# Splitting the crossbar transposes of x between the Sync and Scalar queues in the expert-MLP and rotation pipeline

A Trainium2 kernel in raw Bass, reviewed for correctness before it was run.

## The reference

~~~python
import numpy as np
import jax
import jax.numpy as jnp
def _softmax(x, axis=-1):
    return jax.nn.softmax(x, axis=axis)
def _gelu(x):
    return jax.nn.gelu(x, approximate=True)
def _silu(x):
    return jax.nn.silu(x)
def _sigmoid(x):
    return jax.nn.sigmoid(x)
def _layernorm(x, axis=-1, eps=1e-05):
    m = jnp.mean(x, axis=axis, keepdims=True)
    v = jnp.var(x, axis=axis, keepdims=True)
    return (x - m) / jnp.sqrt(v + eps)
def _scatter_add(tgt, idx, src, axis=0):
    return tgt.at[idx].add(src)
def _segment_sum(src, seg, n):
    return jax.ops.segment_sum(src, seg, n)
kernel_name = 'mk_cond_seq_d2_seqx_r2_309a82'
def setup_inputs(seed: int=0):
    np.random.seed(seed)
    _w = jnp.asarray
    def _rec_inputs():
        import jax
        import jax.numpy as jnp
        _rk = jax.random.key(seed)
        x = -0.0002928 + 1 * jax.random.normal(jax.random.fold_in(_rk, 1), (128, 128, 512), jnp.float32)
        _lenS = 128 - jax.random.randint(jax.random.fold_in(_rk, 7), (128,), 0, max(1, 128 // 4) + 1, jnp.int32)
        _lenS2 = 128 - jax.random.randint(jax.random.fold_in(_rk, 8), (128,), 0, max(1, 128 // 4) + 1, jnp.int32)
        itok_B_0_7 = jax.random.randint(jax.random.fold_in(_rk, 11), (128,), 0, 8, jnp.int32)
        condB_theta = jax.random.uniform(jax.random.fold_in(_rk, 12), (128,), jnp.float32, 0.0, 0.983423)
        condB_phi = jax.random.uniform(jax.random.fold_in(_rk, 13), (128,), jnp.float32, 0.0, 0.961312)
        return (x, itok_B_0_7, condB_theta, condB_phi)
    x, itok_B_0_7, condB_theta, condB_phi = _rec_inputs()
    def _L0_cond_setup():
        import jax, jax.numpy as jnp
        import numpy as np
        E, H, I = (8, 512, 2048)
        B, S = (4, 512)
        LN_EPS = 1e-12
        key = jax.random.key(seed)
        ks = jax.random.split(key, 8)
        x = jax.random.normal(ks[0], (B, S, H), dtype=jnp.float32)
        expert_idx = jax.random.randint(ks[1], (B,), 0, E, dtype=jnp.int64)
        Wi = jax.random.normal(ks[2], (E, H, I), dtype=jnp.float32) * 0.02
        bi = jnp.zeros((E, I), dtype=jnp.float32)
        Wo = jax.random.normal(ks[3], (E, I, H), dtype=jnp.float32) * 0.02
        bo = jnp.zeros((E, H), dtype=jnp.float32)
        gamma = jnp.ones((E, H), dtype=jnp.float32)
        beta = jnp.zeros((E, H), dtype=jnp.float32)
        return {'input_tensor': x, 'expert_idx': expert_idx, 'Wi': Wi, 'bi': bi, 'Wo': Wo, 'bo': bo, 'gamma': gamma, 'beta': beta}
    _L0_cond_all = _L0_cond_setup()
    _L0_cond_in = {k: v for k, v in _L0_cond_all.items() if k in ('Wi', 'bi', 'Wo', 'bo', 'gamma', 'beta')}
    del _L0_cond_all
    def _L1_cond_setup():
        import jax, jax.numpy as jnp
        import numpy as np
        key = jax.random.key(seed)
        k1, k2, k3 = jax.random.split(key, 3)
        B, N, D = (16, 2048, 512)
        embeddings = jax.random.normal(k1, (B, N, D), dtype=jnp.float32)
        theta = jax.random.uniform(k2, (B,), dtype=jnp.float32)
        phi = jax.random.uniform(k3, (B,), dtype=jnp.float32)
        return {'embeddings': embeddings, 'theta': theta, 'phi': phi}
    _L1_cond_all = _L1_cond_setup()
    _L1_cond_in = {k: v for k, v in _L1_cond_all.items() if k in ()}
    del _L1_cond_all
    return {'x': x, 'itok_B_0_7': itok_B_0_7, 'condB_theta': condB_theta, 'condB_phi': condB_phi, 'L0_cond_Wi': _L0_cond_in['Wi'], 'L0_cond_bi': _L0_cond_in['bi'], 'L0_cond_Wo': _L0_cond_in['Wo'], 'L0_cond_bo': _L0_cond_in['bo'], 'L0_cond_gamma': _L0_cond_in['gamma'], 'L0_cond_beta': _L0_cond_in['beta']}
def reference(x, itok_B_0_7, condB_theta, condB_phi, L0_cond_Wi, L0_cond_bi, L0_cond_Wo, L0_cond_bo, L0_cond_gamma, L0_cond_beta):
    import jax
    import jax.numpy as jnp
    def _L0_cond_ref(input_tensor, expert_idx, Wi, bi, Wo, bo, gamma, beta):
        import jax, jax.numpy as jnp
        import numpy as np
        E, H, I = (8, 512, 2048)
        B, S = (4, 512)
        LN_EPS = 1e-12
        Wi_b = Wi[expert_idx]
        bi_b = bi[expert_idx]
        Wo_b = Wo[expert_idx]
        bo_b = bo[expert_idx]
        g_b = gamma[expert_idx]
        be_b = beta[expert_idx]
        h = jax.nn.gelu(jnp.einsum('bsh,bhi->bsi', input_tensor, Wi_b) + bi_b[:, None, :], approximate=False)
        o = jnp.einsum('bsi,bih->bsh', h, Wo_b) + bo_b[:, None, :]
        r = o + input_tensor
        mu = jnp.mean(r, axis=-1, keepdims=True)
        var = jnp.mean(jnp.square(r - mu), axis=-1, keepdims=True)
        y = (r - mu) * jax.lax.rsqrt(var + LN_EPS)
        return y * g_b[:, None, :] + be_b[:, None, :]
    def _L1_cond_ref(embeddings, theta, phi):
        import jax, jax.numpy as jnp
        import numpy as np
        B, N, D = embeddings.shape
        e = embeddings.reshape(B, N, D // 4, 4)
        ct = jnp.cos(theta)[:, None, None]
        st = jnp.sin(theta)[:, None, None]
        cp = jnp.cos(phi)[:, None, None]
        sp = jnp.sin(phi)[:, None, None]
        x0, x1, x2, x3 = (e[..., 0], e[..., 1], e[..., 2], e[..., 3])
        out = jnp.stack([x0 * ct + x1 * st, -x0 * st + x1 * ct, x2 * cp + x3 * sp, -x2 * sp + x3 * cp], axis=-1)
        return out.reshape(B, N, D)
    x = _L0_cond_ref(x, itok_B_0_7, L0_cond_Wi, L0_cond_bi, L0_cond_Wo, L0_cond_bo, L0_cond_gamma, L0_cond_beta)
    x = _L1_cond_ref(x, condB_theta, condB_phi)
    return x
_drawn_inputs = setup_inputs
def setup_inputs(seed=0):
    import zlib
    import numpy as np
    out = dict(_drawn_inputs(seed))
    spreads = {'L0_cond_bi': (0.0, 0.1),
     'L0_cond_bo': (0.0, 0.1),
     'L0_cond_gamma': (1.0, 0.2),
     'L0_cond_beta': (0.0, 0.1)}
    factors = {}
    for name, (base, spread) in spreads.items():
        noise = np.random.default_rng([zlib.crc32(name.encode()), seed]).standard_normal(out[name].shape)
        drawn = base * np.exp(spread * noise) if base else spread * noise
        out[name] = jnp.asarray(drawn.astype(out[name].dtype))
    for name, factor in factors.items():
        out[name] = (out[name] * factor).astype(out[name].dtype)
    return out
~~~

## The kernel before

This version passed the check below.

~~~python
import concourse.bass as bass
from concourse import mybir
from contextlib import ExitStack
F32 = mybir.dt.float32
F16 = mybir.dt.float16
I32 = mybir.dt.int32
ALU = mybir.AluOpType
ACT = mybir.ActivationFunctionType
AX = mybir.AxisListType
ADD_LANES = bass.bass_isa.ReduceOp.add
P = 128
BANK = 512
LN_EPS = 1e-12
EXP1 = 1 << 23
EXP2 = 1 << 24
SCALE, INVERSE, BOUND = 204, 50, 65
SCALE_F, INVERSE_F = 268, -14
TWO_PI_PARTS = (6.28125, 0.0019350051879882812, 3.0199159819567e-07)
TO_INTEGER = 1.5 * 2.0 ** 23
BELOW_PI = 3.1415925
class Steps:
    def __init__(self, engine, sem):
        self.engine, self.sem, self.n = engine, sem, 0
    def step(self, ins):
        ins.then_inc(self.sem, 1)
        self.n += 1
        self.engine.wait_ge(self.sem, self.n)
    def clear(self):
        self.engine.sem_clear(self.sem)
        self.n = 0
def expert_mlp_rotate_kernel(nc, x, itok, theta, phi, Wi, bi, Wo, bo, gamma, beta, out):
    S, T, H = x.shape
    E, _, I = Wi.shape
    KH, KI = H // P, I // P
    NB = I // BANK
    GC = KI // NB
    Q = 4
    QN = H * I // P // Q
    XB = 5
    assert T == P and S == P and H == BANK and E % 2 == 0 and NB == Q == KH
    ctx = ExitStack()
    with ctx:
        def sb(name, shape, dt=F32):
            return ctx.enter_context(nc.sbuf_tensor(name, shape, dt))
        def pb(name, shape, dt=F32):
            return ctx.enter_context(nc.psum_tensor(name, shape, dt))
        def sem(name):
            return ctx.enter_context(nc.semaphore(name))
        wi16 = sb("wi16", [P, 2, 2, KH, I], F16)
        wo16 = sb("wo16", [P, 2, 2, KI, H], F16)
        staged = sb("staged", [P, 2, QN])
        bi_all = sb("bi_all", [P, 2, I])
        bgb_all = sb("bgb_all", [P, 2, 3, H])
        h16 = sb("h16", [P, NB, 2, BANK], F16)
        hT16 = sb("hT16", [P, 2, NB, 2, GC, P], F16)
        xbuf = sb("xbuf", [P, XB, H])
        x16 = sb("x16", [P, 2, H], F16)
        xT16 = sb("xT16", [P, 2, 2, KH, P], F16)
        y = sb("y", [P, H])
        rot = sb("rot", [P, S, 6])
        tab = sb("tab", [1, 3 * S + 2 * E + 1], I32)
        BATCH, RANK, BUF, EXPERT, BEFORE = 0, S, 2 * S, 3 * S, 3 * S + E
        tok = sb("tok", [P, 7])
        SS, SX, ZS, TM, TB = (tok[:, j:j + 1] for j in range(5))
        HSCALE = [tok[:, j:j + 1] for j in (5, 6)]
        inv = sb("inv", [P, XB, 2])
        ISX, ISH = range(2)
        ex = sb("ex", [P, 2, 4])
        IWI, AWI, NBI, IWO = range(4)
        wscale = sb("wscale", [P, 2])
        ln = sb("ln", [P, 16])
        consts = sb("consts", [P, 6], I32)
        pool_s = sb("pool_s", [P, 4])
        boot_ss = sb("boot_ss", [P, 2 * Q + 3])
        ones_m = sb("ones_m", [P, P])
        spare = sb("spare", [P, 1])
        z_ps = pb("z_ps", [P, NB, BANK])
        o_ps = pb("o_ps", [P, 2, BANK])
        r_ps = pb("r_ps", [P, H])
        boot_ps = pb("boot_ps", [P, BANK])
        hid = hT16[:, 0].rearrange("p n a c t -> p (n a c t)").bitcast(F32)
        keys_i = hid[:, 0:129].bitcast(I32)
        iota_i = hid[:, 132:261].bitcast(I32)
        keys_e = hid[:, 264:393]
        keys_k = hid[:, 396:525]
        iota_f = hid[:, 528:657]
        less = hid[:, 660:788]
        onehot = hid[:, 792:920]
        onehot_r = hid[:, 924:924 + E]
        after_r = hid[:, 940:940 + E + 1]
        ones = hid[:, 960:961]
        cols = hid[:, 964:980]
        angle = hid[:, 980:1010]
        spread = hid[:, 1024:1024 + 4 * P]
        s_idx = sem("s_idx")
        s_angin = sem("s_angin")
        s_iota = sem("s_iota")
        s_pool = sem("s_pool")
        s_dve = sem("s_dve")
        s_act = sem("s_act")
        s_ang = sem("s_ang")
        s_sin = sem("s_sin")
        s_less = sem("s_less")
        s_rankp = sem("s_rankp")
        s_onehot = sem("s_onehot")
        s_tabp = sem("s_tabp")
        s_tables = sem("s_tables")
        s_braw = [sem(f"s_braw{i}") for i in range(2 * Q)]
        s_bsq = sem("s_bsq")
        s_bsqb = sem("s_bsqb")
        s_bsqd = sem("s_bsqd")
        s_bsum = sem("s_bsum")
        s_bscale = sem("s_bscale")
        s_bhi = sem("s_bhi")
        s_blo = sem("s_blo")
        s_bias = [sem(f"s_bias{i}") for i in range(2)]
        s_bgb = [sem(f"s_bgb{i}") for i in range(2)]
        s_bbias = sem("s_bbias")
        s_bbgb = sem("s_bbgb")
        s_stage = [sem(f"s_stage{i}") for i in range(2)]
        s_wi = sem("s_wi")
        s_wo = sem("s_wo")
        s_x = [sem(f"s_x{i}") for i in range(2)]
        s_y = sem("s_y")
        s_sq = sem("s_sq")
        s_sx = sem("s_sx")
        s_xT = sem("s_xT")
        s_xhi = sem("s_xhi")
        s_xlo = sem("s_xlo")
        s_g1 = sem("s_g1")
        s_z = sem("s_z")
        s_free = sem("s_free")
        s_gelu = sem("s_gelu")
        s_hT = [sem(f"s_hT{i}") for i in range(NB)]
        s_hhi = sem("s_hhi")
        s_hlo = [sem(f"s_hlo{i}") for i in range(NB)]
        s_g2 = sem("s_g2")
        s_res = sem("s_res")
        s_ln = sem("s_ln")
        s_turn = sem("s_turn")
        s_done = sem("s_done")
        block = ctx.enter_context(nc.Block())
        def slot_value(engine, table, s, top, least=0):
            return engine.value_load(tab[0:1, bass.ds(s + table, 1)], min_val=least, max_val=top)
        def pipeline(engine, iteration):
            iteration(1, 1)
            iteration(2, 0)
            with engine.Fori(0, (S - 8) // 4) as i:
                for j in range(4):
                    iteration(i * 4 + (3 + j), (1 + j) % 2, True)
            for s in range(3 + (S - 8) // 4 * 4, S + 2):
                iteration(s, s % 2)
        def there(s, d, inner):
            return inner or 0 <= s + d < S
        def wi_quarter(e, q):
            return Wi[bass.ds(e, 1), q * P:(q + 1) * P, :].rearrange("e p n -> p (e n)")
        def wo_quarter(e, q):
            rows = slice(q * GC * P, (q + 1) * GC * P)
            return Wo[bass.ds(e, 1), rows, :].rearrange("e (c p) n -> p (e c) n", p=P)
        def by_rows(region):
            return region.rearrange("p (c n) -> p c n", n=H)
        def load_bi(queue, e, b, landed):
            queue.dma_start(bi_all[:, b, :], bi[bass.ds(e, 1), :].broadcast_to([P, I])).then_inc(landed, 16)
        def load_bgb(queue, e, b, landed):
            for j, v in enumerate((bo, gamma, beta)):
                queue.dma_start(bgb_all[:, b, j, :], v[bass.ds(e, 1), :].broadcast_to([P, H])).then_inc(landed, 16)
        @block.sync
        def _(sp):
            sp.dma_start(keys_i[:, 0:S], itok.partition_broadcast(P)).then_inc(s_idx, 16)
            sp.dma_start(keys_i[:, S:S + 1], itok.rearrange("(p o) -> p o", o=1)).then_inc(s_idx, 16)
            sp.dma_start(angle[:, 0:1], theta.rearrange("(p o) -> p o", o=1)).then_inc(s_angin, 16)
            sp.dma_start(angle[:, 1:2], phi.rearrange("(p o) -> p o", o=1)).then_inc(s_angin, 16)
            sp.wait_ge(s_tables, 1)
            e0 = slot_value(sp, EXPERT, 0, E - 1)
            raw = wi16[:, 1].rearrange("p a k n -> p (a k n)").bitcast(F32)
            for q in range(Q):
                sp.dma_start(raw[:, q * QN:(q + 1) * QN], wi_quarter(e0, q)).then_inc(s_braw[q], 16)
            load_bi(sp, e0, 0, s_bbias)
            def transpose_x(k):
                sp.wait_ge(s_xlo, 1)
                sp.sem_clear(s_xlo)
                sp.dma_start_transpose(xT16[:, k].rearrange("p a k t -> p (a k) t"),
                                       x16[:].rearrange("p a n -> p (a n)")).then_inc(s_xT, 16)
            def transpose_h(n, k):
                sp.wait_ge(s_hlo[n], 1)
                sp.sem_clear(s_hlo[n])
                sp.dma_start_transpose(hT16[:, k, n].rearrange("p a c t -> p (a c) t"),
                                       h16[:, n].rearrange("p a t -> p (a t)")).then_inc(s_hT[n], 16)
            def iteration(s, k, inner=False):
                if there(s, 1, inner):
                    transpose_x(1 - k)
                if there(s, 0, inner):
                    for n in range(NB):
                        transpose_h(n, k)
            iteration(-1, 1)
            raw = wo16[:, 1].rearrange("p a k n -> p (a k n)").bitcast(F32)
            for q in range(Q):
                sp.dma_start(by_rows(raw[:, q * QN:(q + 1) * QN]), wo_quarter(e0, q)).then_inc(s_braw[Q + q], 16)
            iteration(0, 0)
            pipeline(sp, iteration)
        @block.gpsimd
        def _(pool):
            g = nc.gpsimd
            chain = Steps(pool, s_pool)
            g.iota(iota_i[:, 0:S], [[1, S]], base=0, channel_multiplier=0)
            g.iota(iota_i[:, S:S + 1], [[1, 1]], base=0, channel_multiplier=1)
            for j, c in enumerate((EXP2, EXP1, SCALE * EXP1, INVERSE * EXP1, (INVERSE + 30) * EXP1,
                                   BOUND * EXP1)):
                g.memset(consts[:, j:j + 1], c)
            g.memset(ones_m[:], 1.0).then_inc(s_iota, 1)
            def scale_of(ss, scale_out, outs, chain):
                c = consts
                chain.step(g.tensor_tensor(pool_s[:, 1:2].bitcast(I32), ss.bitcast(I32), c[:, 0:1], ALU.divide))
                chain.step(g.tensor_tensor(pool_s[:, 2:3].bitcast(I32), pool_s[:, 1:2].bitcast(I32), c[:, 1:2], ALU.mult))
                t = pool_s[:, 2:3].bitcast(I32)
                if scale_out is not None:
                    chain.step(g.tensor_tensor(scale_out.bitcast(I32), c[:, 2:3], t, ALU.subtract))
                for o, j in outs:
                    chain.step(g.tensor_tensor(o.bitcast(I32), t, c[:, j:j + 1], ALU.add))
            def scales(what, ss, b, chain):
                col = lambda k: ex[:, b, k:k + 1]
                if what == "wi":
                    scale_of(ss, wscale[:, 0:1], [(col(IWI), 3), (col(AWI), 4)], chain)
                elif what == "wo":
                    scale_of(ss, wscale[:, 1:2], [(col(IWO), 3)], chain)
                else:
                    scale_of(ss, None, [(col(NBI), 5)], chain)
            PIECE = 512
            def fold(acc):
                w = QN // 2
                while w:
                    chain.step(g.tensor_tensor(acc[:, 0:w], acc[:, 0:w], acc[:, w:2 * w], ALU.add))
                    w //= 2
                return acc[:, 0:1]
            def split(hi, lo, raw, scale):
                chain.step(g.tensor_scalar(hi, raw, scale, 1.0, ALU.mult, ALU.mult))
                chain.step(g.tensor_scalar(raw, raw, scale, 1.0, ALU.mult, ALU.mult))
                chain.step(g.tensor_tensor(lo, raw, hi, ALU.subtract))
            pool.wait_ge(s_tables, 1)
            e0 = slot_value(pool, EXPERT, 0, E - 1)
            pool.wait_ge(s_braw[2 * Q - 1], 16)
            load_bgb(pool, e0, 0, s_bbgb)
            pool.wait_ge(s_blo, 2 * Q)
            g.engine_nop().then_inc(s_wo, 1)
            def rank(r, b):
                chain.clear()
                boot = r == 1
                e = slot_value(pool, EXPERT, r, E - 1)
                before = None if boot else slot_value(pool, BEFORE, r - 1, S, 1)
                def stage(j):
                    m, q = j // (2 * Q), j % Q
                    to = staged[:, j % 2, :]
                    if m == 0:
                        pool.dma_start(to, wi_quarter(e, q)).then_inc(s_stage[j % 2], 16)
                    else:
                        pool.dma_start(by_rows(to), wo_quarter(e, q)).then_inc(s_stage[j % 2], 16)
                def quarter(j):
                    pool.wait_ge(s_stage[j % 2], ((r - 1) * 2 * Q + j // 2 + 1) * 16)
                    return staged[:, j % 2, :]
                def used(j):
                    if j + 2 < 4 * Q:
                        stage(j + 2)
                stage(0)
                stage(1)
                j = 0
                for m, w in enumerate((wi16, wo16)):
                    hi = w[:, b, 0].rearrange("p k n -> p (k n)")
                    lo = w[:, b, 1].rearrange("p k n -> p (k n)")
                    room = lo.bitcast(F32)
                    acc, sq = room[:, 0:QN], room[:, QN:2 * QN]
                    for q in range(Q):
                        raw = quarter(j)
                        if j == 0 and not boot:
                            pool.wait_ge(s_res, before)
                        if j == 2 * Q and not boot:
                            pool.wait_ge(s_ln, before)
                        for at in range(0, QN, PIECE):
                            p = slice(at, at + PIECE)
                            to = (acc if q == 0 else sq)[:, p]
                            chain.step(g.tensor_tensor(to, raw[:, p], raw[:, p], ALU.mult))
                            if q:
                                chain.step(g.tensor_tensor(acc[:, p], acc[:, p], sq[:, p], ALU.add))
                        used(j)
                        if j == 0:
                            load_bi(pool, e, b, s_bias[b])
                        if j == 2 * Q:
                            load_bgb(pool, e, b, s_bgb[b])
                        j += 1
                    fold(acc)
                    chain.step(g.partition_all_reduce(pool_s[:, 0:1], acc[:, 0:1], P, ADD_LANES))
                    scales(("wi", "wo")[m], pool_s[:, 0:1], b, chain)
                    if m == 0:
                        pool.wait_ge(s_bias[b], (r + 1) // 2 * 16)
                        chain.step(g.tensor_tensor(acc, bi_all[:, b, :], bi_all[:, b, :], ALU.mult))
                        fold(acc)
                        scales("bi", acc[:, 0:1], b, chain)
                    for q in range(Q):
                        raw = quarter(j)
                        for at in range(0, QN, PIECE):
                            p, o = slice(at, at + PIECE), slice(q * QN + at, q * QN + at + PIECE)
                            split(hi[:, o], lo[:, o], raw[:, p], wscale[:, m:m + 1])
                        used(j)
                        j += 1
                    if m == 1:
                        pool.wait_ge(s_bgb[b], (r + 1) // 2 * 48)
                    g.engine_nop().then_inc((s_wi, s_wo)[m], 1)
            for r in range(1, E):
                rank(r, r % 2)
        @block.scalar
        def _(act):
            a = nc.scalar
            chain = Steps(act, s_act)
            def load_x(s, k, b):
                act.dma_start(xbuf[:, bass.ds(s % XB, 1), :].rearrange("p a n -> p (a n)"),
                              x[bass.ds(b, 1), :, :].rearrange("a t n -> t (a n)")).then_inc(s_x[k], 16)
            def x_of(s):
                return xbuf[:, bass.ds(s % XB, 1), :].rearrange("p a n -> p (a n)")
            def fetch_x(s, k):
                b = slot_value(act, BATCH, s, S - 1)
                if not isinstance(s, int) or s >= XB:
                    act.wait_ge(s_res, s - XB + 1)
                load_x(s, k, b)
            def sum_x(s, k):
                act.wait_ge(s_x[k], 16)
                act.sem_clear(s_x[k])
                a.activation(boot_ps[:], x_of(s), ACT.Square, accum_out=SS).then_inc(s_sq, 1)
            def hi_x(s):
                act.wait_ge(s_sx, 1)
                act.sem_clear(s_sx)
                a.activation(x16[:, 0, :], x_of(s), ACT.Copy, scale=SX).then_inc(s_xhi, 1)
            def gelu_bank(s, k, n):
                bank = z_ps[:, n, :]
                act.wait_ge(s_z, s * NB + n + 1)
                a.activation(bank, bank, ACT.Gelu).then_inc(s_gelu, 1)
                act.wait_ge(s_gelu, s * NB + n + 1)
                if not isinstance(s, int) or s >= 1:
                    act.wait_ge(s_hT[n], s * 16)
                a.activation(h16[:, n, 0, :], bank, ACT.Copy, scale=HSCALE[k]).then_inc(s_hhi, 1)
            half = lambda ap, j: ap.rearrange("p (d f) -> p d f", f=4)[:, :, 2 * j:2 * j + 2]
            def turn_own(s):
                for j in range(2):
                    last = a.activation(half(y[:], j), half(r_ps[:], j), ACT.Copy,
                                        scale=rot[:, bass.ds(s, 1), j:j + 1].rearrange("p a n -> p (a n)"))
                last.then_inc(s_turn, 1)
            def store(s):
                b = slot_value(act, BATCH, s, S - 1)
                act.wait_ge(s_done, s + 1)
                act.dma_start(out[bass.ds(b, 1), :, :].rearrange("a t n -> t (a n)"), y[:]).then_inc(s_y, 16)
            def iteration(s, k, inner=False):
                ahead, here, last = inner or 3 <= s < S - 1, there(s, 0, inner), there(s, -2, inner)
                if ahead:
                    hi_x(s + 1)
                if there(s, 2, inner) and (inner or s != 1):
                    fetch_x(s + 2, k)
                if there(s, -3, inner):
                    store(s - 3)
                if here:
                    gelu_bank(s, k, 0)
                    gelu_bank(s, k, 1)
                    gelu_bank(s, k, 2)
                if there(s, -3, inner):
                    act.wait_ge(s_y, (s - 2) * 16)
                if inner or 1 <= s < S - 2:
                    act.wait_ge(s_xT, (s + 2) * 16)
                if here:
                    gelu_bank(s, k, 3)
                elif last:
                    act.wait_ge(s_ln, s - 1)
                if last:
                    turn_own(s - 2)
                if there(s, 2, inner) and (inner or s != 1):
                    sum_x(s + 2, k)
            raws = [w[:, 1].rearrange("p a k n -> p (a k n)").bitcast(F32) for w in (wi16, wo16)]
            his = [w[:, 0, 0].rearrange("p k n -> p (k n)") for w in (wi16, wo16)]
            drop = his[1].bitcast(F32)[:, 0:QN]
            def squares(m, q):
                act.wait_ge(s_braw[m * Q + q], 16)
                n = m * Q + q
                chain.step(a.activation(drop, raws[m][:, q * QN:(q + 1) * QN], ACT.Square,
                                        accum_out=boot_ss[:, n:n + 1]))
                a.nop().then_inc(s_bsq, 1)
            def bias_squares():
                act.wait_ge(s_bbias, 16)
                for h in range(2):
                    chain.step(a.activation(drop[:, 0:I // 2], bi_all[:, 0, h * I // 2:(h + 1) * I // 2], ACT.Square,
                                            accum_out=boot_ss[:, 2 * Q + 1 + h:2 * Q + 2 + h]))
                a.nop().then_inc(s_bsqb, 1)
            def hi_parts(m):
                act.wait_ge(s_bscale, m + 1)
                for q in range(Q):
                    c = slice(q * QN, (q + 1) * QN)
                    a.activation(his[m][:, c], raws[m][:, c], ACT.Copy,
                                 scale=wscale[:, m:m + 1]).then_inc(s_bhi, 1)
            act.wait_ge(s_tables, 1)
            load_x(0, 0, slot_value(act, BATCH, 0, S - 1))
            act.wait_ge(s_ang, 1)
            a.activation(angle[:, 20:24], angle[:, 16:20], ACT.Sin).then_inc(s_sin, 1)
            a.activation(spare[:], angle[:, 16:17], ACT.Gelu)
            squares(0, 0)
            act.wait_ge(s_tables, 2)
            sum_x(0, 0)
            squares(0, 1)
            fetch_x(1, 1)
            hi_x(0)
            squares(0, 2)
            squares(0, 3)
            sum_x(1, 1)
            hi_parts(0)
            bias_squares()
            act.wait_ge(s_xT, 16)
            hi_x(1)
            for q in range(Q - 1):
                squares(1, q)
            iteration(0, 0)
            fetch_x(3, 1)
            act.wait_ge(s_xT, 32)
            hi_x(2)
            hi_parts(1)
            sum_x(3, 1)
            act.wait_ge(s_xT, 48)
            hi_x(3)
            pipeline(act, iteration)
            store(S - 1)
            act.wait_ge(s_y, 16 * S)
        @block.vector
        def _(dve):
            v = nc.vector
            chain = Steps(dve, s_dve)
            step = chain.step
            step(v.memset(ones, 1.0))
            dve.wait_ge(s_idx, 32)
            dve.wait_ge(s_iota, 1)
            step(v.tensor_copy(keys_e, keys_i))
            step(v.tensor_copy(iota_f, iota_i))
            step(v.tensor_scalar(keys_k, keys_e, 0.0, float(E), ALU.is_lt, ALU.mult))
            step(v.tensor_tensor(keys_e, keys_e, keys_k, ALU.add))
            step(v.tensor_scalar(keys_e, keys_e, 0.0, E - 1.0, ALU.max, ALU.min))
            step(v.scalar_tensor_tensor(out=keys_k, in0=keys_e, scalar=float(S), in1=iota_f, op0=ALU.mult, op1=ALU.add))
            least = cols[0:1, 5:7].bitcast(I32)
            step(v.tensor_reduce(cols[0:1, 5:6], keys_k[0:1, 0:S], AX.X, ALU.min))
            step(v.tensor_copy(least[:, 1:2], cols[0:1, 5:6]))
            step(v.tensor_scalar(tab[0:1, EXPERT:EXPERT + 1], least[:, 1:2], S.bit_length() - 1, None, ALU.logical_shift_right))
            v.tensor_scalar(tab[0:1, BATCH:BATCH + 1], least[:, 1:2], S - 1, None, ALU.bitwise_and).then_inc(s_tables, 1)
            dve.wait_ge(s_angin, 32)
            turns, r = angle[:, 4:6], angle[:, 8:10]
            step(v.tensor_scalar(turns, angle[:, 0:2], 1.0 / 6.283185307179586, TO_INTEGER, ALU.mult, ALU.add))
            step(v.tensor_scalar(turns, turns, -TO_INTEGER, None, ALU.add))
            step(v.tensor_copy(r, angle[:, 0:2]))
            for part in TWO_PI_PARTS:
                step(v.scalar_tensor_tensor(out=r, in0=turns, scalar=-part, in1=r, op0=ALU.mult, op1=ALU.add))
            step(v.tensor_scalar(angle[:, 18:20], r, BELOW_PI, -BELOW_PI, ALU.min, ALU.max))
            step(v.scalar_tensor_tensor(out=r, in0=angle[:, 18:20], scalar=-1.0, in1=angle[:, 18:20],
                                        op0=ALU.mult, op1=ALU.max))
            v.tensor_scalar(angle[:, 16:18], r, -1.0, 1.5707963267948966, ALU.mult, ALU.add).then_inc(s_ang, 1)
            pos, start, first, rank, fe = (cols[:, j:j + 1] for j in range(5))
            e_col, k_col, i_col = keys_e[:, S:S + 1], keys_k[:, S:S + 1], iota_f[:, S:S + 1]
            step(v.tensor_scalar(less, keys_k[:, 0:S], k_col, None, ALU.is_lt))
            step(v.reduce_sum(pos, less, AX.X))
            step(v.tensor_scalar(less, keys_e[:, 0:S], e_col, None, ALU.is_lt))
            step(v.reduce_sum(start, less, AX.X))
            step(v.tensor_tensor(first, pos, start, ALU.is_equal))
            step(v.tensor_tensor(fe, first, e_col, ALU.mult))
            step(v.tensor_scalar(onehot, iota_f[:, 0:S], pos, None, ALU.is_equal))
            v.tensor_scalar(less, keys_e[:, 0:S], e_col, None, ALU.is_gt).then_inc(s_less, 1)
            dve.wait_ge(s_rankp, 1)
            step(v.tensor_copy(rank, boot_ps[:, 0:1]))
            step(v.tensor_scalar(onehot_r, iota_f[:, 0:E], rank, None, ALU.is_equal))
            step(v.tensor_scalar(after_r, iota_f[:, 0:E + 1], rank, None, ALU.is_gt))
            v.engine_nop().then_inc(s_onehot, 1)
            dve.wait_ge(s_tabp, 1)
            v.tensor_copy(tab[0:1, BATCH + 1:BATCH + S], boot_ps[0:1, 1:S])
            v.tensor_copy(tab[0:1, EXPERT + 1:EXPERT + E], boot_ps[0:1, 2 * S + 1:2 * S + E])
            v.tensor_copy(tab[0:1, BEFORE:BEFORE + E + 1], boot_ps[0:1, 3 * S:3 * S + E + 1])
            step(v.tensor_copy(tab[0:1, RANK:RANK + S], boot_ps[0:1, S:2 * S]))
            step(v.tensor_scalar(tab[0:1, BUF:BUF + S], tab[0:1, RANK:RANK + S], 1, None, ALU.bitwise_and))
            v.engine_nop().then_inc(s_tables, 1)
            def row(tile, b, cols=slice(None)):
                cols = cols if isinstance(cols, tuple) else (cols,)
                return tile[(slice(None), bass.ds(b, 1), *cols)].rearrange("p a n -> p (a n)")
            def as_int(ap):
                return ap.bitcast(I32)
            def scale_x(s):
                dve.wait_ge(s_sq, s + 1)
                if not isinstance(s, int) or s >= 1:
                    dve.wait_ge(s_xhi, s)
                step(v.tensor_scalar(as_int(TM), as_int(SS), 24, None, ALU.logical_shift_right))
                step(v.tensor_scalar(as_int(row(inv, s % XB, slice(ISX, ISX + 1))), as_int(TM),
                                     float(EXP1), float(INVERSE * EXP1), ALU.mult, ALU.add))
                step(v.tensor_scalar(as_int(SX), as_int(TM), float(-EXP1), float(SCALE * EXP1),
                                     ALU.mult, ALU.add))
                v.engine_nop().then_inc(s_sx, 1)
            def scale_h(s, k, b):
                isx = row(inv, s % XB, slice(ISX, ISX + 1))
                ish = row(inv, s % XB, slice(ISH, ISH + 1))
                of = lambda k: row(ex, b, slice(k, k + 1))
                step(v.tensor_scalar(TB, isx, of(AWI), of(NBI), ALU.mult, ALU.add))
                step(v.tensor_scalar(as_int(TM), as_int(TB), 23, None, ALU.logical_shift_right))
                step(v.tensor_scalar(as_int(HSCALE[k]), as_int(TM), float(-EXP1), float(SCALE_F * EXP1), ALU.mult, ALU.add))
                step(v.tensor_scalar(as_int(ish), as_int(TM), float(EXP1), float(INVERSE_F * EXP1), ALU.mult, ALU.add))
                step(v.tensor_scalar(ZS, isx, of(IWI), None, ALU.mult))
            def z_bank(s, n, b):
                dve.wait_ge(s_g1, s * NB + n + 1)
                hb = slice(n * BANK, (n + 1) * BANK)
                v.scalar_tensor_tensor(out=z_ps[:, n, :], in0=z_ps[:, n, :], scalar=ZS,
                                       in1=row(bi_all, b, hb), op0=ALU.mult, op1=ALU.add).then_inc(s_z, 1)
            def lo_x(s):
                dve.wait_ge(s_xhi, s + 1)
                v.scalar_tensor_tensor(out=x16[:, 1, :], in0=row(xbuf, s % XB), scalar=SX, in1=x16[:, 0, :],
                                       op0=ALU.mult, op1=ALU.subtract).then_inc(s_xlo, 1)
            def lo_group(s, k, n):
                dve.wait_ge(s_hhi, s * NB + n + 1)
                v.scalar_tensor_tensor(out=h16[:, n, 1, :], in0=z_ps[:, n, :], scalar=HSCALE[k], in1=h16[:, n, 0, :],
                                       op0=ALU.mult, op1=ALU.subtract).then_inc(s_hlo[n], 1)
                v.engine_nop().then_inc(s_free, 1)
            os, mean, var, t, rstd = ln[:, 0:1], ln[:, 1:2], ln[:, 2:3], ln[:, 3:4], ln[:, 4:5]
            def residual(s, k, b):
                dve.wait_ge(s_g2, s + 1)
                step(v.tensor_scalar(os, row(inv, s % XB, slice(ISH, ISH + 1)), row(ex, b, slice(IWO, IWO + 1)), None, ALU.mult))
                v.scalar_tensor_tensor(out=r_ps[:], in0=o_ps[:, k, :], scalar=os, in1=row(xbuf, s % XB),
                                       op0=ALU.mult, op1=ALU.add).then_inc(s_res, 1)
            def moments(s, b):
                dve.wait_ge(s_res, s + 1)
                step(v.tensor_tensor(r_ps[:], r_ps[:], row(bgb_all, b, (0, slice(None))), ALU.add))
                step(v.bn_stats(ln[:, 8:14], r_ps[:]))
                step(v.bn_aggr(ln[:, 1:3], ln[:, 8:14]))
                step(v.tensor_scalar(var, var, LN_EPS, None, ALU.add))
            def root():
                step(v.tensor_scalar(as_int(t), as_int(var), 1, None, ALU.logical_shift_right))
                step(v.tensor_scalar(as_int(rstd), as_int(t), -1.0, float(0x5F1FFFF9), ALU.mult, ALU.add))
                step(v.tensor_scalar(t, rstd, rstd, var, ALU.mult, ALU.mult))
                step(v.tensor_scalar(t, t, -0.703952253, 0.703952253 * 2.38924456, ALU.mult, ALU.add))
                step(v.tensor_scalar(rstd, rstd, t, None, ALU.mult))
                step(v.tensor_scalar(t, rstd, rstd, var, ALU.mult, ALU.mult))
                step(v.tensor_scalar(os, t, 0.375, -1.25, ALU.mult, ALU.add))
                step(v.tensor_scalar(t, t, os, 1.875, ALU.mult, ALU.add))
                step(v.tensor_scalar(rstd, rstd, t, None, ALU.mult))
            def normalise(s, b):
                step(v.scalar_tensor_tensor(out=r_ps[:], in0=r_ps[:], scalar=mean, in1=row(bgb_all, b, (1, slice(None))),
                                            op0=ALU.subtract, op1=ALU.mult))
                v.scalar_tensor_tensor(out=r_ps[:], in0=r_ps[:], scalar=rstd, in1=row(bgb_all, b, (2, slice(None))),
                                       op0=ALU.mult, op1=ALU.add).then_inc(s_ln, 1)
            def rotate(s):
                every = lambda ap, j: ap.rearrange("p (d f) -> p f d", f=4)[:, j, :]
                dve.wait_ge(s_turn, s + 1)
                for to, of, sine in ((0, 1, 2), (1, 0, 3), (2, 3, 4), (3, 2, 5)):
                    last = v.scalar_tensor_tensor(out=every(y[:], to), in0=every(r_ps[:], of),
                                                  scalar=row(rot, s, slice(sine, sine + 1)),
                                                  in1=every(y[:], to), op0=ALU.mult, op1=ALU.add)
                last.then_inc(s_done, 1)
            def iteration(s, k, inner=False):
                chain.clear()
                ahead, here = inner or 3 <= s < S - 1, there(s, 0, inner)
                last = there(s, -2, inner)
                b = r = b2 = None
                if here and not inner and s == 0:
                    b, r = 0, 0
                elif here:
                    b, r = slot_value(dve, BUF, s, 1), slot_value(dve, RANK, s, E - 1)
                if ahead:
                    scale_x(s + 1)
                if last:
                    b2 = slot_value(dve, BUF, s - 2, 1)
                    residual(s - 2, k, b2)
                if here:
                    dve.wait_ge(s_wi, r + 1)
                    scale_h(s, k, b)
                if ahead:
                    lo_x(s + 1)
                if here:
                    z_bank(s, 0, b)
                if last:
                    moments(s - 2, b2)
                if here:
                    z_bank(s, 1, b)
                    lo_group(s, k, 0)
                if last:
                    root()
                if here:
                    z_bank(s, 2, b)
                    lo_group(s, k, 1)
                if not inner and s == 1:
                    lo_x(3)
                if last:
                    normalise(s - 2, b2)
                if here:
                    z_bank(s, 3, b)
                    lo_group(s, k, 2)
                    lo_group(s, k, 3)
                if last:
                    rotate(s - 2)
            raws = [w[:, 1].rearrange("p a k n -> p (a k n)").bitcast(F32) for w in (wi16, wo16)]
            his = [w[:, 0, 0].rearrange("p k n -> p (k n)") for w in (wi16, wo16)]
            los = [w[:, 0, 1].rearrange("p k n -> p (k n)") for w in (wi16, wo16)]
            def exponent(ss):
                step(v.tensor_scalar(as_int(TM), as_int(ss), 24, None, ALU.logical_shift_right))
            def matrix_scale(m):
                dve.wait_ge(s_bsum, m + 1)
                total = boot_ss[:, 2 * Q:2 * Q + 1]
                step(v.reduce_sum(total, r_ps[:, m * Q:(m + 1) * Q], AX.X))
                exponent(total)
                v.tensor_scalar(as_int(wscale[:, m:m + 1]), as_int(TM), float(-EXP1), float(SCALE * EXP1),
                                ALU.mult, ALU.add).then_inc(s_bscale, 1)
                for k, c in (((IWI, INVERSE), (AWI, INVERSE + 30)), ((IWO, INVERSE),))[m]:
                    step(v.tensor_scalar(as_int(ex[:, 0, k:k + 1]), as_int(TM), float(EXP1), float(c * EXP1),
                                         ALU.mult, ALU.add))
            def last_squares():
                q, stats = Q - 1, spread[:, 0:6 * QN // BANK]
                mean, var = (spread[:, j:j + 1] for j in (32, 33))
                dve.wait_ge(s_braw[Q + q], 16)
                for j in range(QN // BANK):
                    step(v.bn_stats(stats[:, 6 * j:6 * j + 6], raws[1][:, q * QN + j * BANK:q * QN + (j + 1) * BANK]))
                step(v.bn_aggr(spread[:, 32:34], stats))
                step(v.tensor_scalar(mean, mean, mean, var, ALU.mult, ALU.add))
                v.tensor_scalar(boot_ss[:, Q + q:Q + q + 1], mean, float(QN), None, ALU.mult).then_inc(s_bsqd, 1)
            def bias_scale():
                dve.wait_ge(s_bsqb, 1)
                total = boot_ss[:, 2 * Q:2 * Q + 1]
                step(v.reduce_sum(total, boot_ss[:, 2 * Q + 1:2 * Q + 3], AX.X))
                exponent(total)
                step(v.tensor_scalar(as_int(ex[:, 0, NBI:NBI + 1]), as_int(TM), float(EXP1), float(BOUND * EXP1),
                                     ALU.mult, ALU.add))
            def lo_parts(m, quarters=range(Q)):
                dve.wait_ge(s_bscale, m + 1)
                for q in quarters:
                    c = slice(q * QN, (q + 1) * QN)
                    dve.wait_ge(s_bhi, m * Q + q + 1)
                    v.scalar_tensor_tensor(out=los[m][:, c], in0=raws[m][:, c], scalar=wscale[:, m:m + 1],
                                           in1=his[m][:, c], op0=ALU.mult, op1=ALU.subtract).then_inc(s_blo, 1)
            dve.wait_ge(s_sin, 1)
            for j in range(4):
                step(v.tensor_copy(spread[:, j * P:(j + 1) * P], angle[:, 20 + j:21 + j].to_broadcast([P, P])))
            v.engine_nop().then_inc(s_onehot, 1)
            scale_x(0)
            lo_x(0)
            dve.wait_ge(s_tabp, 2)
            for col, src, sign in ((0, 0, 1), (1, 1, 1), (2, 2, 1), (3, 2, -1), (4, 3, 1), (5, 3, -1)):
                step(v.tensor_scalar(rot[:, :, col], o_ps[:, 0, src * S:(src + 1) * S], float(sign), None, ALU.mult))
            matrix_scale(0)
            scale_x(1)
            lo_parts(0)
            v.engine_nop().then_inc(s_wi, 1)
            bias_scale()
            lo_x(1)
            last_squares()
            iteration(0, 0)
            scale_x(2)
            matrix_scale(1)
            lo_parts(1, range(2))
            lo_x(2)
            lo_parts(1, range(2, Q))
            scale_x(3)
            dve.wait_ge(s_bbgb, 48)
            pipeline(dve, iteration)
        @block.tensor
        def _(pe):
            t = nc.tensor
            fe, first, rank = cols[:, 4:5], cols[:, 2:3], cols[:, 3:4]
            pe.wait_ge(s_less, 1)
            t.matmul(boot_ps[:, 0:1], less, first, start=True, stop=True).then_inc(s_rankp, 1)
            pe.wait_ge(s_onehot, 1)
            t.matmul(boot_ps[0:1, 0:S], iota_f[:, S:S + 1], onehot, start=True, stop=True)
            t.matmul(boot_ps[0:1, S:2 * S], rank, onehot, start=True, stop=True)
            t.matmul(boot_ps[0:1, 2 * S:2 * S + E], fe, onehot_r, start=True, stop=True)
            t.matmul(boot_ps[0:1, 3 * S:3 * S + E + 1], ones, after_r, start=True, stop=True).then_inc(s_tabp, 1)
            pe.wait_ge(s_tables, 2)
            PASSES = ((1, 0), (0, 1), (0, 0))
            def first_product_by_quarters():
                for k in range(KH):
                    pe.wait_ge(s_blo, k + 1)
                    for n in range(NB):
                        cs = slice(n * BANK, (n + 1) * BANK)
                        for a, w in PASSES:
                            last = t.matmul(z_ps[:, n, :], xT16[:, 0, a, k, :], wi16[:, 0, w, k, cs],
                                            start=(k == 0 and (a, w) == PASSES[0]),
                                            stop=(k == KH - 1 and (a, w) == PASSES[-1]))
                        if k == KH - 1:
                            last.then_inc(s_g1, 1)
            def first_product(s, j, n, b):
                pe.wait_ge(s_free, (s - 1) * NB + n + 1)
                cs = slice(n * BANK, (n + 1) * BANK)
                for k in range(KH):
                    for a, w in PASSES:
                        last = t.matmul(z_ps[:, n, :], xT16[:, j, a, k, :], wi16[:, bass.ds(b, 1), w, k, cs],
                                        start=(k == 0 and (a, w) == PASSES[0]),
                                        stop=(k == KH - 1 and (a, w) == PASSES[-1]))
                last.then_inc(s_g1, 1)
            def second_product(s, j, n, b):
                pe.wait_ge(s_hT[n], (s + 1) * 16)
                for c in range(GC):
                    for a, w in PASSES:
                        last = t.matmul(o_ps[:, j, :], hT16[:, j, n, a, c, :], wo16[:, bass.ds(b, 1), w, n * GC + c, :],
                                        start=(n == 0 and c == 0 and (a, w) == PASSES[0]),
                                        stop=(n == NB - 1 and c == GC - 1 and (a, w) == PASSES[-1]))
                if n == NB - 1:
                    last.then_inc(s_g2, 1)
            def iteration(s, k, inner=False):
                back, here = there(s, -1, inner), there(s, 0, inner)
                b = b1 = r1 = None
                if back:
                    b1, r1 = slot_value(pe, BUF, s - 1, 1), slot_value(pe, RANK, s - 1, E - 1)
                if here:
                    b, r = slot_value(pe, BUF, s, 1), slot_value(pe, RANK, s, E - 1)
                    pe.wait_ge(s_xT, (s + 1) * 16)
                    pe.wait_ge(s_wi, r + 1)
                    for n in range(NB):
                        first_product(s, k, n, b)
                if back:
                    pe.wait_ge(s_wo, r1 + 1)
                    if inner or s >= 3:
                        pe.wait_ge(s_res, s - 2)
                    for n in range(NB):
                        second_product(s - 1, 1 - k, n, b1)
            def first_iteration():
                b, r = slot_value(pe, BUF, 1, 1), slot_value(pe, RANK, 1, E - 1)
                pe.wait_ge(s_xT, 32)
                pe.wait_ge(s_wi, r + 1)
                for n in range(NB):
                    first_product(1, 1, n, b)
                for n in range(NB):
                    pe.wait_ge(s_blo, Q + n + 1)
                    second_product(0, 0, n, 0)
            def column_sums(m):
                pe.wait_ge(s_bsq, (m + 1) * Q - m)
                if m == 1:
                    pe.wait_ge(s_bsqd, 1)
                t.matmul(r_ps[:, m * Q:(m + 1) * Q], ones_m[:], boot_ss[:, m * Q:(m + 1) * Q],
                         start=True, stop=True).then_inc(s_bsum, 1)
            pe.wait_ge(s_onehot, 2)
            for j in range(4):
                last = t.matmul(o_ps[:, 0, j * S:(j + 1) * S], spread[:, j * P:(j + 1) * P], onehot, start=True, stop=True)
            last.then_inc(s_tabp, 1)
            column_sums(0)
            pe.wait_ge(s_xT, 16)
            first_product_by_quarters()
            column_sums(1)
            pipeline(pe, lambda s, k, inner=False: first_iteration() if not inner and s == 1 else iteration(s, k, inner))
_INS = ["x", "itok_B_0_7", "condB_theta", "condB_phi", "L0_cond_Wi", "L0_cond_bi", "L0_cond_Wo",
        "L0_cond_bo", "L0_cond_gamma", "L0_cond_beta"]
def kernel(**inputs):
    import numpy as np
    import concourse.bacc as bacc
    from concourse import mybir as mb
    from concourse.bass_utils import run_bass_kernel_spmd
    nc = bacc.Bacc("TRN2", target_bir_lowering=False, num_devices=1,
                   dynamic_dma_scratch_size=1024)
    arrays, args = {}, []
    for name in _INS:
        a = np.ascontiguousarray(inputs[name])
        arrays[f"in_{name}"] = a
        args.append(nc.dram_tensor(f"in_{name}", a.shape, mb.dt.from_np(a.dtype), kind="ExternalInput").ap())
    shape = arrays["in_x"].shape
    args.append(nc.dram_tensor("out", shape, mb.dt.float32, kind="ExternalOutput").ap())
    expert_mlp_rotate_kernel(nc, *args)
    result = run_bass_kernel_spmd(nc, [arrays], core_ids=[0])
    return result.results[0]["out"]
~~~

## The change

The change takes most of the x transposes off the Sync queue, so that in steady state Sync issues only the four hidden-layer transposes per sequence. The Scalar engine, which already makes the high half of x, now waits for the low half and issues the transpose of x(s+1) itself, after the first gelu bank of sequence s. Sync still transposes the first four sequences, where the start-up order differs. Buffers, semaphores and count targets stay as they were.

~~~diff
--- before.py
+++ after.py
@@ -186,9 +186,9 @@
                 sp.sem_clear(s_hlo[n])
                 sp.dma_start_transpose(hT16[:, k, n].rearrange("p a c t -> p (a c) t"),
                                        h16[:, n].rearrange("p a t -> p (a t)")).then_inc(s_hT[n], 16)
             def iteration(s, k, inner=False):
-                if there(s, 1, inner):
+                if not inner and s < 3:
                     transpose_x(1 - k)
                 if there(s, 0, inner):
                     for n in range(NB):
                         transpose_h(n, k)
@@ -327,8 +327,13 @@
             def hi_x(s):
                 act.wait_ge(s_sx, 1)
                 act.sem_clear(s_sx)
                 a.activation(x16[:, 0, :], x_of(s), ACT.Copy, scale=SX).then_inc(s_xhi, 1)
+            def transpose_x(k):
+                act.wait_ge(s_xlo, 1)
+                act.sem_clear(s_xlo)
+                act.dma_start_transpose(xT16[:, k].rearrange("p a k t -> p (a k) t"),
+                                        x16[:].rearrange("p a n -> p (a n)")).then_inc(s_xT, 16)
             def gelu_bank(s, k, n):
                 bank = z_ps[:, n, :]
                 act.wait_ge(s_z, s * NB + n + 1)
                 a.activation(bank, bank, ACT.Gelu).then_inc(s_gelu, 1)
@@ -355,8 +360,11 @@
                 if there(s, -3, inner):
                     store(s - 3)
                 if here:
                     gelu_bank(s, k, 0)
+                if ahead:
+                    transpose_x(1 - k)
+                if here:
                     gelu_bank(s, k, 1)
                     gelu_bank(s, k, 2)
                 if there(s, -3, inner):
                     act.wait_ge(s_y, (s - 2) * 16)
~~~

## The check

The check is the build for the chip, then a run in the instruction-level simulator with its race detector on. The run must end, and the outputs must be finite and agree with the reference within bounds. The ways it can end:

A. it passes
B. a data race: two accesses to the same memory (SBUF, PSUM or DRAM) that nothing orders, a PSUM bank conflict among them
C. a semaphore race: a wait that different increments can meet, or an increment or clear that is not ordered with a wait and can change what the wait sees
D. deadlock or hang: instructions wait on each other for ever, whether the build finds the cycle, the simulator stops, or the run times out
E. NaN or inf turns up in an output or on the way
F. wrong values: finite, but they differ from the reference by more than the check allows
G. a read of memory that was never written or still holds another tile's data, or an access out of bounds
H. the build refuses the kernel: no space, an operand or instruction that the hardware rules do not allow, or a check of the builder such as low-precision accumulation
I. the chip stops the program with an error

## The review, before the run

**Coverage.** S = 128.
- Sync runs `transpose_x` under `not inner and s < 3`, so at s = -1, 0, 1, 2. That covers x0 to x3.
- Scalar runs it under `ahead` (`inner or 3 <= s < S - 1`), so at s = 3..126. That covers x4 to x127.
- The total is 128, with none missed or doubled. The loop covers s = 3..122 and the unrolled tail covers 123..129.
- The first loop trip passes k = 1 for s = 3, so x4 goes to `xT16[:, 0]`. PE reads sequence 4 from slot 0. Parity holds.

**`s_xlo`, now cleared by two engines.**
- The risky point is the handover from x3 to x4. Sync clears `s_xlo` before it issues x3.
- Scalar iteration 2 waits `act.wait_ge(s_xT, (s + 2) * 16)`, which is 64, so x3 has landed. Only then does iteration 3 run `hi_x(4)`.
- Vector's `lo_x(4)` waits `s_xhi` for that. Its increment, and Scalar's wait, therefore both follow Sync's last clear.
- From then on, `hi_x(s+2)` follows Scalar's clear for x(s+1) in program order.

**`s_xT`, incremented from two queues.**
- The sixteen increments of x4 cannot start before the count is 64.
- Iteration s issues x(s+1) after iteration s-1 waited for (s+1)*16, so only one x transpose is ever in flight. PE's `(s + 1) * 16` has one meaning.
- At s = 126 Scalar skips the wait, but no later `hi_x` follows and PE waits for 2048.

**`x16`.** The transpose reads both halves after `s_xlo`. The low half waited for `s_xhi`, so Scalar's own high write is complete. The next `hi_x` comes after the `s_xT` wait.

**`xT16` reuse.** x(s+1) overwrites the slot of x(s-1). Vector's `z_bank(s-1, 3)` waits for the last `s_g1` of s-1, and `lo_x(s+1)` comes later in Vector order. The chain does not need Sync's order. x3 is the exception, because `lo_x(3)` runs before `z_bank(1, 3)`. It stays on Sync behind `transpose_h(3)` of s = 1, which closes it.

**`hT16` and `h16`.** Sync no longer passes an x transpose before h(s,0). The slot is guarded by `residual(s-2)` waiting `s_g2`, ahead of `lo_group(s, k, 0)`, so nothing is lost.

**Deadlock.** Scalar's new wait follows `gelu_bank(s, k, 0)`, which needs `z_bank(s, 0)`. Vector runs `lo_x(s+1)` before that bank, so the increment has already happened. The DMA then needs nothing from Scalar, and the later `s_xT` wait ends.

**Build, values and numerics.** Scalar is a hardware-descriptor queue and may issue a 2-byte transpose. Shapes and access patterns are unchanged, and so is the arithmetic.

**Least trusted place.** `act.dma_start_transpose` now runs beside `sp.dma_start_transpose` with no order between them.
- `gelu_bank(s, k, 0)` waits only for `s_hT[0]`, so h(s-1,3) may still be in flight when x(s+1) starts.
- h(s,0) can start soon after, when `lo_group(s, k, 0)` ends. Nothing makes it wait for `s_xT`.
- The Trainium skill's DMA page says transposes in flight on two streams can silently corrupt both destinations, and that the later must wait for the earlier's full count. On a chip this version is unsafe.
- The byte ranges are disjoint (`x16` to `xT16`, `h16` to `hT16`), so an ordinary memory race check has nothing to report. The skill's hang-debugging page describes the symptom as a result wrong only on hardware.
- Whether this check enforces the crossbar rule is the one open question. If it does, B is the likely report.

Every ordinary dependency closes, so passing is more likely than not, with a real hardware hazard left in.

Chances: A 57, B 28, C 4, D 3, E 1, F 3, G 1, H 2, I 1.

Forecast: A

## The result

The version failed with a data race.

~~~text
RaceCondition: Serialization hazard (transpose DMA then transpose DMA): the earlier instruction completes at semaphore $151 >= 48 and engine Activation has only waited for $151 >= 32 when the current instruction issues; two descriptor streams (different issuing engines or SWDGE queues) may have crossbar transposes in flight at the same time. On trn2 both complete with status ok while whole source rows can land in the wrong columns of both destinations. Make that engine wait for the value the earlier instruction completes at, its full completion count: a smaller count, or waiting only until the earlier instruction has issued, is not enough.
Earlier instruction:
I-136 :  SP DmaTransposeAnt out=[dt.float16@hT16_set+1024:[[8192, 128], [128, 8], [1, 128]]] in=[dt.float16@h16_set+1024:[[4096, 128], [1, 1024]]] tile_src_rows=16 tile_src_cols=128  update:S[s_hT1]+=16
Current instruction:
I-3969 : ACT DmaTransposeAnt out=[dt.float16@xT16_set:[[2048, 128], [128, 8], [1, 128]]] in=[dt.float16@x16_set:[[1024, 128], [1, 1024]]] tile_src_rows=16 tile_src_cols=128  update:S[s_xT]+=16
~~~

## The repair

A later version passed the same check. Against the failing version:

~~~diff
--- before.py
+++ after.py
@@ -176,6 +176,15 @@
             for q in range(Q):
                 sp.dma_start(raw[:, q * QN:(q + 1) * QN], wi_quarter(e0, q)).then_inc(s_braw[q], 16)
             load_bi(sp, e0, 0, s_bbias)
+            def fetch_x(s, k):
+                b = slot_value(sp, BATCH, s, S - 1)
+                sp.wait_ge(s_res, s - XB + 1)
+                sp.dma_start(xbuf[:, bass.ds(s % XB, 1), :].rearrange("p a n -> p (a n)"),
+                             x[bass.ds(b, 1), :, :].rearrange("a t n -> t (a n)")).then_inc(s_x[k], 16)
+            def store(s):
+                b = slot_value(sp, BATCH, s, S - 1)
+                sp.wait_ge(s_done, s + 1)
+                sp.dma_start(out[bass.ds(b, 1), :, :].rearrange("a t n -> t (a n)"), y[:]).then_inc(s_y, 16)
             def transpose_x(k):
                 sp.wait_ge(s_xlo, 1)
                 sp.sem_clear(s_xlo)
@@ -187,8 +196,12 @@
                 sp.dma_start_transpose(hT16[:, k, n].rearrange("p a c t -> p (a c) t"),
                                        h16[:, n].rearrange("p a t -> p (a t)")).then_inc(s_hT[n], 16)
             def iteration(s, k, inner=False):
-                if not inner and s < 3:
+                if there(s, 1, inner):
                     transpose_x(1 - k)
+                if inner or 3 <= s < S - 2:
+                    fetch_x(s + 2, k)
+                if there(s, -3, inner):
+                    store(s - 3)
                 if there(s, 0, inner):
                     for n in range(NB):
                         transpose_h(n, k)
@@ -198,6 +211,7 @@
                 sp.dma_start(by_rows(raw[:, q * QN:(q + 1) * QN]), wo_quarter(e0, q)).then_inc(s_braw[Q + q], 16)
             iteration(0, 0)
             pipeline(sp, iteration)
+            store(S - 1)
         @block.gpsimd
         def _(pool):
             g = nc.gpsimd
@@ -317,8 +331,6 @@
                 return xbuf[:, bass.ds(s % XB, 1), :].rearrange("p a n -> p (a n)")
             def fetch_x(s, k):
                 b = slot_value(act, BATCH, s, S - 1)
-                if not isinstance(s, int) or s >= XB:
-                    act.wait_ge(s_res, s - XB + 1)
                 load_x(s, k, b)
             def sum_x(s, k):
                 act.wait_ge(s_x[k], 16)
@@ -328,11 +340,6 @@
                 act.wait_ge(s_sx, 1)
                 act.sem_clear(s_sx)
                 a.activation(x16[:, 0, :], x_of(s), ACT.Copy, scale=SX).then_inc(s_xhi, 1)
-            def transpose_x(k):
-                act.wait_ge(s_xlo, 1)
-                act.sem_clear(s_xlo)
-                act.dma_start_transpose(xT16[:, k].rearrange("p a k t -> p (a k) t"),
-                                        x16[:].rearrange("p a n -> p (a n)")).then_inc(s_xT, 16)
             def gelu_bank(s, k, n):
                 bank = z_ps[:, n, :]
                 act.wait_ge(s_z, s * NB + n + 1)
@@ -347,23 +354,14 @@
                     last = a.activation(half(y[:], j), half(r_ps[:], j), ACT.Copy,
                                         scale=rot[:, bass.ds(s, 1), j:j + 1].rearrange("p a n -> p (a n)"))
                 last.then_inc(s_turn, 1)
-            def store(s):
-                b = slot_value(act, BATCH, s, S - 1)
-                act.wait_ge(s_done, s + 1)
-                act.dma_start(out[bass.ds(b, 1), :, :].rearrange("a t n -> t (a n)"), y[:]).then_inc(s_y, 16)
             def iteration(s, k, inner=False):
                 ahead, here, last = inner or 3 <= s < S - 1, there(s, 0, inner), there(s, -2, inner)
                 if ahead:
                     hi_x(s + 1)
-                if there(s, 2, inner) and (inner or s != 1):
+                if not inner and s in (0, 2):
                     fetch_x(s + 2, k)
-                if there(s, -3, inner):
-                    store(s - 3)
                 if here:
                     gelu_bank(s, k, 0)
-                if ahead:
-                    transpose_x(1 - k)
-                if here:
                     gelu_bank(s, k, 1)
                     gelu_bank(s, k, 2)
                 if there(s, -3, inner):
@@ -428,7 +426,6 @@
             act.wait_ge(s_xT, 48)
             hi_x(3)
             pipeline(act, iteration)
-            store(S - 1)
             act.wait_ge(s_y, 16 * S)
         @block.vector
         def _(dve):
~~~

## Which parts matter

Each of these was run through the same check:

- only the part of the repair at lines 179 to 179 (from `def transpose_x(k):`) of the failing version: failed with a data race, as before
- only the part of the repair at lines 358 to 431 (from `if there(s, 2, inner) and (inner or s != 1):`) of the failing version: deadlocked ("DeadlockException: Deadlock detected! / simulate(): machine quiescent with 11 timeline(s) still parked — deadlock: /   core 0 I-13069: parked on DeviceAcquire { device: Engine { engine: Pool, component: WAIT_STAGE }, role: OTHER, parts: DeviceParts { mask: 65535, mode: 0 } }")
- the repair without its part at lines 190 to 192 (from `if not inner and s < 3:`) of the failing version: deadlocked ("DeadlockException: Deadlock detected! / simulate(): machine quiescent with 11 timeline(s) still parked — deadlock: /   core 0 I-13086: parked on DeviceAcquire { device: Engine { engine: Pool, component: WAIT_STAGE }, role: OTHER, parts: DeviceParts { mask: 65535, mode: 0 } }")
- the repair without its part at lines 201 to 321 (from `@block.gpsimd`) of the failing version: deadlocked ("DeadlockException: Deadlock detected! / simulate(): machine quiescent with 5 timeline(s) still parked — deadlock: /   core 0 I-13412: parked on SemWait { wait: SyncWait { sync_type: semaphore, id: 140, ant_name: Some("s_y"), wait_mode: sem_ge_imm, wait_value: Some(2048), wait_reg: None }, receive_overhead_ns: 4 }")
- the repair without its part at lines 331 to 335 (from `def transpose_x(k):`) of the failing version: passed the check
- the repair without its part at lines 350 to 353 (from `def store(s):`) of the failing version: passed the check

## Why

**The fault.** After the change, two queues issue crossbar transposes. Sync issues the four `transpose_h` of each sequence, and Scalar issues `act.dma_start_transpose` for x(s+1) under `if ahead:`. In the version before, every transpose was on Sync, so there was one stream. No wait was added to order the two streams.

**Placing the message.** The earlier instruction reads `h16_set+1024` and writes `hT16_set+1024`.
- One n step is 2·BANK = 1024 elements in `h16` and 2·GC·P = 2·4·128 = 1024 in `hT16`. So this is n = 1 in slot k = 0.
- It completes at 48, the third increment of 16 on `s_hT[1]`. Sequences 0, 1 and 2 give 16, 32 and 48, so it is h(2, 1).

The current instruction writes `xT16_set` at offset 0, which is slot `1 - k` = 0, so k = 1 and s is odd.
- Scalar has waited for 32 on `s_hT[1]`. That is `act.wait_ge(s_hT[n], s * 16)` in `gelu_bank(2, 0, 1)`.
- The wait for 48 comes in `gelu_bank(3, 1, 1)`, which stands after `transpose_x(1 - k)` in the code. So s = 3, the first loop trip. The transposed sequence is x4, the first that Scalar issues.

At that point `gelu_bank(3, 1, 0)` has waited for 48 on `s_hT[0]` only. h(2, 1), h(2, 2) and h(2, 3) are all unwaited, and the report names the first of them.

No longer path supplies the order. `z_bank(3, 0)` waits for PE's `first_product(3, ...)`, and PE runs that before `second_product(2, ...)`, which is where it waits for 48.

The reverse direction is also open by the code. Sync's h(s, 0) waits for `s_hlo[0]` and never for `s_xT`. The run stopped earlier, so no report of this is shown (not run).

**What cures it.** Two edits belong together. Sync's guard returns to `if there(s, 1, inner):` before `transpose_x(1 - k)`, and Scalar's `if ahead:` call disappears. All transposes are again on one queue, which removes the second stream. That is a cure and not a silencing.

The repair also moves `fetch_x` and `store` from Scalar to Sync. These are plain DMAs, and the cure does not need them. The version before is the failing version with only the transposes put back on Sync, and it passed.

**What the partial runs decide.**
- Only the new definitions on Sync: the same race, because nothing calls them.
- Only the Scalar edits at 358 to 431, or the repair without 190 to 192: deadlock. In both, Scalar's iterations no longer issue stores, x transposes or fetches after x4, and Sync's iterations issue no store or fetch and transpose x only up to x3. By the code, Scalar at s = 3 reaches `act.wait_ge(s_y, (s - 2) * 16)` first, and no store was ever issued. The printed line names only a Pool instruction, so this is a reading, not a tool statement.
- The repair without 201 to 321: Sync's closing `store(S - 1)` is missing, so 127 stores give 2032, and Scalar's last wait for 2048 never ends. The message shows that value.
- Without 331 to 335, or without 350 to 353: it passes, since these only delete definitions that no longer have a caller.

These deadlocks come from half-moved work, not from the race.

**Not settled.** No partial run of the repair separates the two curing edits from the moved fetch and store; the pass of the version before does. No trace shows whether h(2, 1) was truly still in flight when x4 was issued; the message says "may". Keeping x on Scalar would need waits in both directions (not run).

## On a chip

Yes, it could do harm: by the Trainium skill's DMA page, transposes in flight together on two streams can put whole source rows into wrong columns of both destinations with status ok, so `xT16` and `hT16` could be silently wrong. The code leaves that overlap possible in each direction, but no chip run is shown, so how often it would happen is not known.

## The review in hindsight

The review named the cause and chose another letter. It saw that `act.dma_start_transpose` "now runs beside `sp.dma_start_transpose` with no order between them", that `gelu_bank(s, k, 0)` waits only for `s_hT[0]`, and that the skill asks for the earlier stream's full count. It gave B 28.

Its sentence on disjoint byte ranges is right for a check that compares bytes, and it left "Whether this check enforces the crossbar rule" open. What went wrong is the weight: with that question open, it held passing more likely than not. The remark it cites about a result wrong only on hardware describes a symptom and says nothing of what the check enforces.

No line of the kernel could show the detector's rules. What the code did show was a documented ordering rule broken in the first loop trip: 48 is needed on `s_hT[1]`, and 32 has been waited for. The version before passed with all transposes on one queue, so its pass gave no sign that the detector would accept two.

The review pointed at h(s-1, 3), but h(s-1, 1) and h(s-1, 2) were equally open. Its traces of coverage, of the `s_xlo` handover and of `s_xT` are not contradicted by the run.

## What to carry to other kernels

When a change moves a DMA transpose to another issuing engine, list every transpose left on the old one and find, for each pair and in both directions, a wait for the full completion count before the later one is issued. Disjoint source and destination bytes do not make such a pair safe, and this check reports it as a race. A wait on one semaphore of a family, such as `s_hT[0]`, does not by itself show that the transposes issued later and counted on the others are complete. If no such wait exists, keep all transposes on one queue.
